# A change to a kernel

A Trainium2 kernel in raw Bass. Each change is traced through the code before it is run; then its result is given, and at the end why.

## The inputs

The reference program's inputs, by name, type and shape:

~~~text
L0_attn_query: float32 [2, 512, 256]
L0_attn_w_q: float32 [256, 2048]
L0_attn_b_q: float32 [2048]
L0_attn_w_k: float32 [256, 2048]
L0_attn_b_k: float32 [2048]
L0_attn_w_v: float32 [256, 2048]
L0_attn_b_v: float32 [2048]
L0_attn_w_o: float32 [2048, 256]
L0_attn_b_o: float32 [256]
L0_ffn_wg_router: float32 [32, 256]
L0_ffn_w_gate: float32 [32, 256, 176]
L0_ffn_w_up: float32 [32, 256, 176]
L0_ffn_w_down: float32 [32, 176, 256]
L0_ffn_ws_gate: float32 [256, 352]
L0_ffn_ws_up: float32 [256, 352]
L0_ffn_ws_down: float32 [352, 256]
L0_c: float32 [2, 256]
L0_wmod: float32 [256, 1536]
L1_attn_Wq: float32 [192, 256]
L1_attn_Wk: float32 [192, 256]
L1_attn_Wv: float32 [384, 256]
L1_attn_Wa: float32 [6, 256]
L1_attn_Wb: float32 [6, 256]
L1_attn_A_log: float32 [6]
L1_attn_dt_bias: float32 [6]
L1_attn_conv_q_w: float32 [192, 1, 4]
L1_attn_conv_k_w: float32 [192, 1, 4]
L1_attn_conv_v_w: float32 [384, 1, 4]
L1_attn_Wg: float32 [384, 256]
L1_attn_norm_w: float32 [64]
L1_attn_Wo: float32 [256, 384]
L1_ffn_gate_w: float32 [32, 256]
L1_ffn_w_gate_up: float32 [32, 256, 352]
L1_ffn_w_down: float32 [32, 176, 256]
L1_ffn_ws_gate_up: float32 [256, 704]
L1_ffn_ws_down: float32 [352, 256]
L1_c: float32 [2, 256]
L1_wmod: float32 [256, 1536]
~~~

## The kernel

This version passes the check below. Parts that the changes do not touch are left out, as marked.

~~~python
from contextlib import ExitStack, contextmanager
import numpy as np
import concourse.bass as bass
import concourse.mybir as mybir
F32 = mybir.dt.float32
# ... lines 6 to 11 stand in the diff
P = 128
B, T, D = 2, 512, 256
TOK = B * T
NT = TOK // P
TB = T // P
KT = D // P
NMOD = 6 * D
HEADS, HD = 16, 128
SCALE = float(HD) ** -0.5
E, TOPK, F = 32, 6, 176
FH = F // 2
FS = 2 * F
HOTS = 4
EARLY = 3
FS_CHUNKS = [(0, 128), (128, 128), (256, 96)]
CAP = [2 * (TOK * TOPK // E), 48]
GROUPS, GTOP = 8, 3
ROUTE_SCALE = 16.0
SLOTS = 384
SB = SLOTS // P
DH, DK, DV = 6, 32, 64
QKV = DH * (2 * DK + DV)
CH = 96
NCH = QKV // CH
TAPS = 4
LEVELS = [2, 4, 8, 16, 32, 64]
NEG = -1.0e30
CF = {}
_at = 0
for _n, _w in (("ident", P), ("after", P), ("upto", P), ("ones", DK), ("base0", E), ("base1", E),
               ("token", NT), ("lev", (len(LEVELS) + 1) * P)):
    CF[_n] = (_at, _at + _w)
    _at += _w
CF_W = _at
CB = {}
_at = 0
for _n, _w in (("ident", P), ("future", P), ("past", P), ("before", P), ("ones", P), ("iota", P)):
    CB[_n] = (_at, _at + _w)
    _at += _w
CB_W = _at
def constants():
    i = np.arange(P)
    cf = np.zeros((P, CF_W), np.float32)
    cf[:, slice(*CF["ident"])] = np.eye(P)
    cf[:, slice(*CF["after"])] = i[:, None] > i[None, :]
    cf[:, slice(*CF["upto"])] = i[:, None] <= i[None, :]
    cf[:, slice(*CF["ones"])] = 1.0
    for n in (0, 1):
        cf[:, slice(*CF[f"base{n}"])] = (np.arange(E) * CAP[n] - E * CAP[n])[None, :]
    cf[:, slice(*CF["token"])] = i[:, None] + P * np.arange(NT)[None, :]
    at = CF["lev"][0]
    for s in [1] + LEVELS:
        j, k = i[:, None], i[None, :]
        cf[:, at:at + P] = (j // (2 * s) == k // (2 * s)) & (j // s % 2 == 0) & (k // s % 2 == 1)
        at += P
    cb = np.zeros((P, CB_W), np.float32)
    cb[:, slice(*CB["ident"])] = np.eye(P)
    cb[:, slice(*CB["future"])] = np.where(i[None, :] > i[:, None], NEG, 0.0)
    cb[:, slice(*CB["past"])] = np.where(i[None, :] < i[:, None], NEG, 0.0)
    cb[:, slice(*CB["before"])] = i[:, None] < i[None, :]
    cb[:, slice(*CB["ones"])] = 1.0
    cb[:, slice(*CB["iota"])] = i[None, :]
    return cf, cb.astype(mybir.dt.np(BF16))
SEMS = []
@contextmanager
def stage(nc, *names, gathers=0):
    NAMES["stage"] = NAMES.get("stage", 0) + 1
    guards = [nc.semaphore(f"{n}_s{NAMES['stage']}") for n in names]
    sems = [g.__enter__() for g in guards]
    SEMS.append((gathers, guards, sems))
    yield sems
def renew(nc):
    with nc.Block() as block:
        @block.sync
        def _(sp):
            for n, _, sems in SEMS:
                for s in sems[n:]:
# ... lines 89 to 104 left out
class Modulation:
    NAMES = ["c_in", "silu_done", "rep_done", "rows_full", "rows_used"]
    FILLS = [(b, c) for b in range(B) for c in range(NMOD // 512)]
    def __init__(self, nc, k, ctx, sems, layer):
        self.nc, self.k, self.layer = nc, k, layer
        self.c_in, self.silu_done, self.rep_done, self.rows_full, self.rows_used = sems
# ... lines 111 to 117 left out
    def scalar_silu(self, act):
        act.wait_ge(self.c_in, 32)
        self.nc.scalar.activation(self.ct[:], self.ct[:], ACT.Silu).then_inc(self.silu_done, 1)
# ... lines 121 to 132 left out
    def scalar_rows(self, act):
        for n, (b, c) in enumerate(self.FILLS):
            act.wait_ge(self.rows_full, n + 1)
            self.nc.scalar.copy(self.k.mod[:, self.layer, b, 512 * c:512 * c + 512],
# ... lines 137 to 148 left out
class Norm:
    NAMES = ["moments", "root", "shaped", "scaled", "hT_full", "hT_used"]
    def __init__(self, nc, k, ctx, sems, layer, shift, banks):
        self.nc, self.k, self.layer, self.shift, self.banks = nc, k, layer, shift, banks
        self.moments, self.root, self.shaped, self.scaled, self.hT_full, self.hT_used = sems
# ... lines 154 to 156 left out
    def vector_moments(self, step, half):
# ... lines 158 to 164 left out
        s = slice(half * TB, (half + 1) * TB)
        v.tensor_scalar_add(self.rt[:, s], self.mv[:, s, 1], 1e-5).then_inc(self.moments, 1)
    def scalar_root(self, act, half):
        s = slice(half * TB, (half + 1) * TB)
        act.wait_ge(self.moments, half + 1)
        self.nc.scalar.activation(self.rt[:, s], self.rt[:, s], ACT.Sqrt).then_inc(self.root, 1)
    def vector_scale(self, dve, step, half):
        v, k = self.nc.vector, self.k
        s = slice(half * TB, (half + 1) * TB)
# ... lines 174 to 176 left out
        for t in tiles:
            last = v.tensor_scalar(k.h[:, t], k.x[:, t], self.mv[:, t, 0:1], self.rt[:, t:t + 1],
                                   ALU.subtract, ALU.mult)
# ... lines 180 to 194 left out
        for kt in range(KT):
# ... lines 196 to 202 left out
    def scalar_evacuate(self, act, half):
        for kt in range(KT):
            act.wait_ge(self.hT_full, half * KT + kt + 1)
            self.nc.scalar.copy(self.k.hT[:, kt, half * T:(half + 1) * T],
# ... lines 207 to 248 left out
def attention_stage(nc, k, attn):
    names = ["w0_in", "w1_in", "bias_in", "pj0_full", "pj1_full", "pj0_used", "pj1_used", "s_full", "max_done",
             "p_done", "sums_inv", "p_scaled", "t0_full", "t1_full", "t0_used", "t1_used", "o_full", "o_used"]
    with stage(nc, *names) as sems, ExitStack() as ctx:
        (w0_in, w1_in, bias_in, pj0_full, pj1_full, pj0_used, pj1_used, s_full, max_done, p_done, sums_inv,
         p_scaled, t0_full, t1_full, t0_used, t1_used, o_full, o_used) = sems
        w_in = [w0_in, w1_in]
        pj_full, pj_used = [pj0_full, pj1_full], [pj0_used, pj1_used]
        def sb(name, shape, dt=F32):
            return ctx.enter_context(sbuf(nc, name, shape, dt))
# ... lines 259 to 272 left out
        with nc.Block() as block:
            @block.sync
            def _(sp):
                sp.dma_start(bias[:], k.ins["b_qkv"]).then_inc(bias_in, 16)
                for h in range(2):
                    sp.dma_start(w[:, h], k.ins["w_qkv"][h]).then_inc(w_in[h], 16)
                def load(h, slot):
                    sp.wait_ge(pj_full[1], 3 * (h - 1))
                    sp.dma_start(w[:, slot], k.ins["w_qkv"][bass.ds(h, 1)].rearrange("o p a b c -> (o p) a b c")
                                 ).then_inc(w_in[slot], 16)
# ... lines 283 to 286 left out
            def _(pe):
                pe.wait_ge(bias_in, 16)
                fill = [0, 0]
                def project(h, slot, parts, banks=(0, 1)):
                    if "q" in parts:
                        pe.wait_ge(w_in[slot], 8 * (h - slot) + 16)
# ... lines 293 to 311 left out
                def scores(h, slot, b):
                    u = 2 * h + b
                    pe.wait_ge(pj_used[b], 3 * h + 2)
                    for n, tiles in enumerate(s_banks):
                        if not (isinstance(u, int) and u == 0):
                            pe.wait_ge(p_done, 3 * u + n - 2)
                        for q, col in tiles:
                            nk = (q + 1) * P
                            nc.tensor.matmul(k.ps[:, S0 + n, col:col + nk],
                                             qT[:, slot, b * T + q * P:b * T + (q + 1) * P],
                                             kT[:, slot, b * T:b * T + nk], start=True, stop=False)
                            last = nc.tensor.matmul(k.ps[:, S0 + n, col + nk - P:col + nk], k.identb, k.future,
# ... lines 324 to 381 left out
            def _(dve):
# ... lines 383 to 388 left out
                def maxima(h, b):
                    u = 2 * h + b
                    for n, tiles in enumerate(s_banks):
                        dve.wait_ge(s_full, 3 * u + n + 1)
                        for q, col in tiles:
                            last = nc.vector.tensor_reduce(nmax[:, b, q:q + 1], k.ps[:, S0 + n, col:col + (q + 1) * P],
# ... lines 395 to 416 left out
                dve.sem_inc(t0_used, 1)
# ... lines 418 to 437 left out
            def _(act):
# ... lines 439 to 444 left out
                def evac_v(h, slot, b):
                    act.wait_ge(pj_full[b], 3 * h + 3)
                    nc.scalar.copy(v[:, slot, b * TB:(b + 1) * TB].rearrange("p t d -> p (t d)"),
                                   k.ps[:, PJ + b, :]).then_inc(pj_used[b], 1)
                def exponentials(h, b):
# ... lines 450 to 452 left out
                    for n, tiles in enumerate(s_banks):
                        act.wait_ge(max_done, 3 * u + n + 1)
                        for q, col in tiles:
                            last = nc.scalar.activation(pr[:, b, at[q][0]:at[q][1]],
                                                        k.ps[:, S0 + n, col:col + (q + 1) * P], ACT.Exp,
                                                        bias=nmax[:, b, q:q + 1], accum_out=sums[:, b, q:q + 1])
                        last.then_inc(p_done, 1)
                def evac_t1(h, b):
                    act.wait_ge(t1_full, 2 * h + b + 1)
                    nc.scalar.copy(pt[:, b, 512:1024], k.ps[:, T0 + 1, :]).then_inc(t1_used, 1)
# ... lines 463 to 480 left out
                act.sem_inc(t1_used, 1)
                act.sem_inc(o_used, 1)
# ... lines 483 to 491 left out
class AttentionOut:
    NAMES = ["b_in", "y_full", "y_used"]
    def __init__(self, nc, k, ctx, sems, attn, wo):
        self.nc, self.k, self.attn, self.wo = nc, k, attn, wo
        self.b_in, self.y_full, self.y_used = sems
# ... lines 497 to 500 left out
    def tensor_tile(self, pe, t, bank):
# ... lines 502 to 509 left out
        last.then_inc(self.y_full, 1)
    def vector_tile(self, dve, step, t, bank):
# ... lines 512 to 514 left out
        dve.wait_ge(self.y_full, t + 1)
        step(v.tensor_tensor(y, k.ps[:, bank, 0:D], self.bo[:], ALU.add))
        dve.sem_inc(self.y_used, 1)
# ... lines 518 to 527 left out
class DeltaOut:
    NAMES = ["w_in", "n_in", "sq_done", "sum_done", "root_done", "w_done", "og_done", "t_full", "t_used", "y_full",
             "y_used"]
    NJ = DH * DV // P
    def __init__(self, nc, k, ctx, sems, gate, o_all):
        self.nc, self.k, self.gate, self.o_all = nc, k, gate, o_all
        (self.w_in, self.n_in, self.sq_done, self.sum_done, self.root_done, self.w_done, self.og_done, self.t_full,
         self.t_used, self.y_full, self.y_used) = sems
        def sb(name, shape):
            return ctx.enter_context(sbuf(nc, name, shape, F32))
# ... lines 538 to 543 left out
    def sync_loads(self, sp):
        sp.dma_start(self.wo[:], self.k.ins["w_o1"]).then_inc(self.w_in, 16)
        for i in range(P // DV):
            sp.dma_start(self.nw[i * DV:(i + 1) * DV, :], self.k.ins["norm_w"].unsqueeze(1)).then_inc(self.n_in, 16)
    def gpsimd_before(self, pool):
        g_ = self.nc.gpsimd
        for t in range(NT):
            g_.tensor_tensor(self.o_all[:, t], self.o_all[:, t], self.gate[:, t], ALU.mult).then_inc(self.sq_done, 1)
            pool.wait_ge(self.sq_done, 2 * t + 1)
            g_.tensor_tensor(self.sq[:, t], self.o_all[:, t], self.o_all[:, t], ALU.mult).then_inc(self.sq_done, 1)
    def vector_before(self, dve, step, half):
        v, ms = self.nc.vector, self.ms[:, half * TB:(half + 1) * TB]
        if half == 0:
            dve.wait_ge(self.w_in, 16)
# ... lines 558 to 573 left out
    def scalar_tile(self, act, t):
        act.wait_ge(self.t_full, t + 1)
        if t >= 2:
            act.wait_ge(self.y_full, t - 1)
        self.nc.scalar.copy(self.ogT[:, t % 2].rearrange("p j t -> p (j t)"),
# ... lines 579 to 587 left out
    def tensor_tile(self, pe, t, bank):
# ... lines 589 to 599 left out
        last.then_inc(self.y_full, 1)
    def vector_tile(self, dve, step, t, bank):
        v, k, y = self.nc.vector, self.k, self.y[:, t % 2]
        dve.wait_ge(self.y_full, t + 1)
        step(v.tensor_tensor(y, k.ps[:, bank, 0:D], k.mod[:, 1, t // TB, 2 * D:3 * D], ALU.mult))
        dve.sem_inc(self.y_used, 1)
        step(v.tensor_tensor(k.x[:, t], k.x[:, t], y, ALU.add))
def route_stage(nc, k, n, h_dram, Residual, *residual_buffers):
    cap, trash, na = CAP[n], E * CAP[n], E * CAP[n] // P
    HIT, OUT = 10.0, -1.0e4
    TAKEN, NONE = 3.0e38, -3.0e38
    names = ["w_in", "logits_full", "key_done", "exp_done", "sel_done", "place_full", "hot_b_done", "hot_a_done",
             "rhs_done", "hot_used", "dve_step", "ws_in", "gu_full", "gate_done", "act_done",
             "y_full", "y_done", "h_out"]
    with stage(nc, *names) as sems, stage(nc, *Norm.NAMES) as norm_sems, \
            stage(nc, *Residual.NAMES) as residual_sems, ExitStack() as ctx:
        (w_in, logits_full, key_done, exp_done, sel_done, place_full, hot_b_done, hot_a_done, rhs_done,
         hot_used, dve_step, ws_in, gu_full, gate_done, act_done, y_full, y_done, h_out) = sems
        def sb(name, shape, dt=F32):
            return ctx.enter_context(sbuf(nc, name, shape, dt))
# ... lines 620 to 641 left out
        wgu = sb("wsgu", [P, KT, 2, FS])
        wd = sb("wsd", [P, 3, D])
        gate = sb("sgate", [P, 2, T])
        up = sb("sup", [P, 2, T])
        ac = sb("sact", [P, 3, TOK])
        iota = k.cb[:, slice(*CB["iota"])]
        before, ones = k.cb[:, slice(*CB["before"])], k.cb[:, slice(*CB["ones"])]
        LOGITS, TABLE, GUB, YB = 0, 1, 2, 6
# ... lines 650 to 652 left out
        with nc.Block() as block:
            @block.sync
            def _(sp):
                residual.sync_loads(sp)
                sp.dma_start(wr[:], k.ins[f"router{n}"]).then_inc(w_in, 16)
                sp.dma_start(wgu[:], k.ins[f"ws_gu{n}"]).then_inc(ws_in, 16)
                for c, (at, w) in enumerate(FS_CHUNKS):
                    sp.dma_start(wd[0:w, c], k.ins[f"ws_down{n}"][at:at + w, :]).then_inc(ws_in, 16)
# ... lines 661 to 664 left out
            def _(pe):
                def shared_gate_up(m):
                    half, c, at, w = units[m]
                    if m >= 2:
                        pe.wait_ge(gate_done, m - 1)
                    for gu in range(2):
                        for kt in range(KT):
                            last = nc.tensor.matmul(k.ps[0:w, GUB + 2 * (m % 2) + gu, :], wgu[:, kt, gu, at:at + w],
                                                    k.hT[:, kt, half * T:(half + 1) * T],
                                                    start=kt == 0, stop=kt == KT - 1)
                    last.then_inc(gu_full, 1)
                def shared_down(t):
                    pe.wait_ge(act_done, 3 * (t // TB + 1))
                    if t < 2:
                        pe.wait_ge(residual.y_used, NT)
                    else:
                        pe.wait_ge(y_done, t - 1)
                    for c, (at, w) in enumerate(FS_CHUNKS):
                        last = nc.tensor.matmul(k.ps[:, YB + t % 2, 0:D], ac[0:w, c, t * P:(t + 1) * P], wd[0:w, c],
                                                start=c == 0, stop=c == 2)
                    last.then_inc(y_full, 1)
                for t in range(NT):
                    residual.tensor_tile(pe, t, YB + t % 2)
# ... lines 688 to 695 left out
                pe.wait_ge(w_in, 16)
# ... lines 697 to 721 left out
            def _(act):
                def shared_act(m):
                    half, c, at, w = units[m]
                    act.wait_ge(gu_full, m + 1)
                    if m >= 2:
                        act.wait_ge(act_done, m - 1)
                    nc.scalar.copy(up[0:w, m % 2], k.ps[0:w, GUB + 2 * (m % 2) + 1, :])
                    nc.scalar.activation(gate[0:w, m % 2], k.ps[0:w, GUB + 2 * (m % 2), :], ACT.Silu
                                         ).then_inc(gate_done, 1)
# ... lines 731 to 745 left out
                for t in range(NT):
                    act.wait_ge(y_full, t + 1)
                    nc.scalar.copy(k.sh[:, t], k.ps[:, YB + t % 2, 0:D]).then_inc(y_done, 1)
# ... lines 749 to 755 left out
            def _(pool):
# ... lines 757 to 759 left out
                for m, (half, c, at, w) in enumerate(units):
                    pool.wait_ge(gate_done, m + 1)
                    nc.gpsimd.tensor_tensor(ac[0:w, c, half * T:(half + 1) * T], gate[0:w, m % 2], up[0:w, m % 2],
                                            ALU.mult).then_inc(act_done, 1)
            @block.vector
            def _(dve):
# ... lines 766 to 771 left out
                for half in range(2):
                    for t in range(half * TB, (half + 1) * TB):
                        residual.vector_tile(dve, step, t, YB + t % 2)
# ... lines 775 to 777 left out
                step(v.tensor_copy(lg[:], k.ps[:, LOGITS, 0:NT * E].rearrange("p (t e) -> p t e", e=E)))
                if n == 1:
                    step(v.tensor_reduce(gx[:, :, 0:GROUPS], lg[:].rearrange("p t (g e) -> p t g e", g=GROUPS),
                                         axis=X, op=ALU.max))
                    for t in range(NT):
                        last = v.max(gm[:, t], gx[:, t, 0:GROUPS])
                    step(last)
                    step(v.memset(gm[:, :, GTOP:8], NONE))
                    for t in range(NT):
                        last = v.match_replace(gx[:, t], gm[:, t], gx[:, t], TAKEN)
                    step(last)
                    step(v.tensor_scalar(gx[:], gx[:], 1.0e38, None, ALU.is_ge))
                    step(v.tensor_tensor(lg[:].rearrange("p t (g e) -> p t g e", g=GROUPS),
                                         lg[:].rearrange("p t (g e) -> p t g e", g=GROUPS),
                                         gx[:, :, 0:GROUPS].unsqueeze(3).broadcast_to([P, NT, GROUPS, E // GROUPS]),
                                         ALU.mult))
                step(v.tensor_reduce(mx[:], lg[:], axis=X, op=ALU.max))
                step(v.tensor_tensor(lg[:], lg[:], mx[:].unsqueeze(2).broadcast_to([P, NT, E]), ALU.subtract))
                v.tensor_scalar_max(key[:, :, 0:E], lg[:], -88.0).then_inc(key_done, 1)
                dve.wait_ge(key_done, 1)
                for t in range(NT):
                    last = v.max(m8[:, t], key[:, t, 0:E])
                step(last)
                step(v.memset(m8[:, :, TOPK:8], OUT))
                for t in range(NT):
                    last = v.match_replace(rep[:, t], m8[:, t], key[:, t], HIT)
                step(last)
                step(v.tensor_scalar(sel[:], rep[:, :, 0:E], HIT / 2, None, ALU.is_ge))
                v.tensor_copy(selb[:], sel[:]).then_inc(sel_done, 1)
                dve.wait_ge(exp_done, 1)
                step(v.tensor_reduce(z[:], ex[:], axis=X, op=ALU.add))
                step(v.reciprocal(z[:], z[:]))
                step(v.tensor_tensor(ex[:], ex[:], z[:].unsqueeze(2).broadcast_to([P, NT, E]), ALU.mult))
                step(v.tensor_tensor(ex[:], ex[:], sel[:], ALU.mult))
                if n == 0:
                    step(v.tensor_reduce(z[:], ex[:], axis=X, op=ALU.add))
                    step(v.tensor_scalar_add(z[:], z[:], 1e-20))
                    step(v.reciprocal(z[:], z[:]))
                    step(v.tensor_tensor(ex[:], ex[:], z[:].unsqueeze(2).broadcast_to([P, NT, E]), ALU.mult))
                else:
                    step(v.tensor_scalar(ex[:], ex[:], ROUTE_SCALE, None, ALU.mult))
                dve.wait_ge(place_full, 1)
                place = k.ps[:, LOGITS, 0:NT * E].rearrange("p (t e) -> p t e", e=E)
                base = k.cf[:, slice(*CF[f"base{n}"])].unsqueeze(1).broadcast_to([P, NT, E])
                step(v.tensor_scalar(valid[:], place, float(cap), None, ALU.is_lt))
                step(v.tensor_tensor(ex[:], ex[:], valid[:], ALU.mult))
                step(v.tensor_tensor(sv[:], place, base, ALU.add))
                step(v.tensor_tensor(sv[:], sv[:], valid[:], ALU.mult))
                step(v.scalar_tensor_tensor(sv[:], sv[:], float(trash + 1), sel[:], ALU.add, ALU.mult))
                step(v.tensor_scalar_add(sv[:], sv[:], -1.0))
                for t in range(NT):
                    last = v.max(s8[:, t], sv[:, t])
                step(last)
                top = s8[:, :, 0:TOPK]
                step(v.tensor_scalar(ai[:], top, -63.5, 1.0 / P, ALU.add, ALU.mult))
                step(v.tensor_copy(af[:], ai[:]))
                step(v.scalar_tensor_tensor(bf[:], af[:], -float(P), top, ALU.mult, ALU.add))
                for t in range(NT):
                    if t >= HOTS:
                        dve.wait_ge(hot_used, t - HOTS + 1)
                        dve.wait_ge(rhs_done, t - HOTS + 1)
                    v.tensor_tensor(hot_a[:, t % HOTS], iota[:, 0:na].unsqueeze(1).broadcast_to([P, TOPK, na]),
                                    af[:, t].unsqueeze(2).broadcast_to([P, TOPK, na]), ALU.is_equal
                                    ).then_inc(hot_a_done, 1)
                    v.tensor_tensor(hot_b[:, t % HOTS], iota.unsqueeze(1).broadcast_to([P, TOPK, P]),
                                    bf[:, t].unsqueeze(2).broadcast_to([P, TOPK, P]), ALU.is_equal
                                    ).then_inc(hot_b_done, 1)
                step(v.tensor_copy(k.slot[:], top))
                step(v.tensor_tensor(eq[:], sv[:].unsqueeze(2).broadcast_to([P, NT, TOPK, E]),
                                     top.unsqueeze(3).broadcast_to([P, NT, TOPK, E]), ALU.is_equal))
                step(v.tensor_tensor(eq[:], eq[:], ex[:].unsqueeze(2).broadcast_to([P, NT, TOPK, E]), ALU.mult))
# ... lines 849 to 857 stand in the diff
    WS = 4
# ... lines 859 to 884 stand in the diff
                def load(e, slot):
                    sp.dma_start(wgu[:, slot], k.ins[f"w_gu{n}"][bass.ds(e, 1)]
                                 .rearrange("o p a b c -> (o p) a b c")).then_inc(w_in[slot], 16)
                    sp.dma_start(wd[:, slot], k.ins[f"w_down{n}"][bass.ds(e, 1)]
                                 .rearrange("o p a b -> (o p) a b")).then_inc(w_in[slot], 16)
                for e in range(WS):
# ... lines 891 to 897 stand in the diff
                nc.gpsimd.memset(zero[:], 0.0).then_inc(zero_done, 1)
                def gather(g, slot):
                    nc.gpsimd.tensor_copy(ids[:, slot], k.table[:, bass.ds(g * SB, SB)]).then_inc(ids_done, 1)
                    pool.wait_ge(ids_done, g + 1)
                    pool.sem_inc(ids_seen, 1)
                    for s in range(SB):
                        nc.gpsimd.indirect_dma_start(
                            out=xe[:, slot, s], out_offset=None, in_=h_dram,
                            in_offset=bass.IndirectOffsetOnAxis(ap=ids[:, slot, s:s + 1], axis=0),
                        ).then_inc(x_in[slot], 16)
                for g in range(XS):
# ... lines 909 to 949 stand in the diff
                        transpose(turn, i + 2)
                    if per > 1 and i == U - 1:
                        if not last:
                            transpose(turn, GU)
                        down(turn, i)
                    if not (last and i == U - 1):
                        gate_up(turn, i + 1)
                    if not (per > 1 and i == U - 1):
                        down(turn, i)
                for j in range(XS):
                    transpose(0, j)
                gate_up(0, 0)
                with pe.Fori(0, turns - 1) as turn:
                    for i in range(U):
                        step(turn, i, False)
                for i in range(U):
                    step(turns - 1, i, True)
            @block.scalar
            def _(act):
                def output(turn, i):
                    e, slot = turn * U + i, i % 2
# ... lines 971 to 993 stand in the diff
                    if per > 1 and i == U - 1 and not last:
                        slots_on_chip(turn, GU)
# ... lines 996 to 1002 stand in the diff
                    for i in range(U):
                        step(turn, i, False)
                for i in range(U):
                    step(turns - 1, i, True)
                for s in y_out:
                    act.wait_ge(s, 16 + 16 * E // 2)
# ... lines 1009 to 1023 stand in the diff
                    if per > 1 and i == U - 1 and not last:
# ... lines 1025 to 1031 stand in the diff
                    for i in range(U):
                        step(turn, i, False)
                for i in range(U):
                    step(turns - 1, i, True)
class Combine:
    NAMES = ["g0_in", "g1_in", "g2_in", "g3_in", "tile_done"]
    BUFS = 4
    def __init__(self, nc, k, ctx, sems, n, y_dram):
        self.nc, self.k, self.n, self.y_dram = nc, k, n, y_dram
        self.g_in, self.tile_done = sems[:self.BUFS], sems[self.BUFS]
        self.rows = ctx.enter_context(sbuf(nc, "rows", [P, self.BUFS, TOPK, D], F32))
        self.acc = ctx.enter_context(sbuf(nc, "acc", [P, 2, D], F32))
    def gpsimd_tile(self, pool, t):
        if t >= self.BUFS:
            pool.wait_ge(self.tile_done, t - self.BUFS + 1)
        for c in range(TOPK):
            self.nc.gpsimd.indirect_dma_start(
                out=self.rows[:, t % self.BUFS, c], out_offset=None, in_=self.y_dram,
                in_offset=bass.IndirectOffsetOnAxis(ap=self.k.slot[:, t, c:c + 1], axis=0),
            ).then_inc(self.g_in[t % self.BUFS], 16)
    def vector_tile(self, dve, step, t):
        v, k, acc = self.nc.vector, self.k, self.acc[:, t % 2]
        dve.wait_ge(self.g_in[t % self.BUFS], 16 * TOPK * (t // self.BUFS + 1))
        for c in range(TOPK):
            step(v.scalar_tensor_tensor(acc, self.rows[:, t % self.BUFS, c], k.wk[:, t, c:c + 1],
                                        k.sh[:, t] if c == 0 else acc, ALU.mult, ALU.add))
        step(v.tensor_tensor(acc, acc, k.mod[:, self.n, t // TB, 5 * D:6 * D], ALU.mult))
        step(v.tensor_tensor(k.x[:, t], k.x[:, t], acc, ALU.add))
        dve.sem_inc(self.tile_done, 1)
def last_stage(nc, k, y_dram, out):
    with stage(nc, *Combine.NAMES, gathers=Combine.BUFS) as sems, stage(nc, "dve_step", "out_done") as (
            dve_step, out_done), ExitStack() as ctx:
        combine = Combine(nc, k, ctx, sems, 1, y_dram)
        with nc.Block() as block:
            @block.gpsimd
            def _(pool):
                for t in range(NT):
                    combine.gpsimd_tile(pool, t)
            @block.vector
            def _(dve):
                step = Steps(dve, dve_step)
                for t in range(NT):
                    combine.vector_tile(dve, step, t)
            @block.sync
            def _(sp):
                for t in range(NT):
                    sp.wait_ge(combine.tile_done, t + 1)
                    sp.dma_start(out[:, t], k.x[:, t]).then_inc(out_done, 16)
                sp.wait_ge(out_done, 16 * NT)
SK, SKB, SQ, SQG, SKBG, SKE, SVB = range(7)
def delta_project_stage(nc, k, y_dram, qkv, gate, g, scl, tot):
    names = ["w_in", "v_in", "ab_full", "x0_full", "x1_full", "x0_used", "x1_used", "tap_done", "conv_done", "t_full", "t_used",
             "gate_full", "gate_used", "abs_done", "exp_done", "sig_done", "sq_done", "root_done", "g_done",
             "cum_full", "cum_done", "dve_step"]
    with stage(nc, *names) as sems, stage(nc, *Combine.NAMES, gathers=Combine.BUFS) as combine_sems, \
            stage(nc, *Modulation.NAMES) as mod_sems, stage(nc, *Norm.NAMES) as norm_sems, ExitStack() as ctx:
        (w_in, v_in, ab_full, x0_full, x1_full, x0_used, x1_used, tap_done, conv_done, t_full, t_used, gate_full, gate_used,
         abs_done, exp_done, sig_done, sq_done, root_done, g_done, cum_full, cum_done, dve_step) = sems
        x_full, x_used = [x0_full, x1_full], [x0_used, x1_used]
        def sb(name, shape, dt=F32):
            return ctx.enter_context(sbuf(nc, name, shape, dt))
        NGAB = DH * DV + 2 * DH
        wq = sb("wq", [P, KT, QKV])
        wg = sb("wg", [P, KT, NGAB])
        cw = sb("cw", [CH, NCH, TAPS])
        al = sb("al", [P, 2, DH])
        cv = sb("cv", [CH, 2, T])
        ab = sb("ab", [P, NT, 2 * DH])
        xa = sb("xa", [P, NT, DH])
        u = sb("u", [P, NT, DH])
        s = sb("s", [P, NT, DH])
        s2 = sb("s2", [P, NT, DH])
# ... lines 1104 to 1111 left out
        with nc.Block() as block:
            @block.sync
            def _(sp):
                sp.dma_start(wg[:], k.ins["w_gab"]).then_inc(w_in, 16)
                sp.dma_start(wq[:], k.ins["w_qkv1"]).then_inc(w_in, 16)
# ... lines 1117 to 1120 left out
            def _(pe):
# ... lines 1122 to 1145 left out
                pe.wait_ge(w_in, 32)
# ... lines 1147 to 1168 left out
                nc.tensor.matmul(k.ps[:, CUM, 0:n], k.cf[:, slice(*CF["upto"])], gf, start=True, stop=True)
                nc.tensor.matmul(k.ps[:, CUM, n:2 * n], k.cf[:, slice(*CF["after"])], gf, start=True, stop=True)
                nc.tensor.matmul(k.ps[0:DK, CUM, 2 * n:3 * n], k.cf[:, slice(*CF["ones"])], gf,
# ... lines 1172 to 1180 left out
            def _(act):
# ... lines 1182 to 1188 left out
                def convolved(m):
                    b, c = divmod(m, NCH)
                    act.wait_ge(t_full, m + 1)
                    nc.scalar.activation(qkv[:, b * TB:(b + 1) * TB, c * CH:(c + 1) * CH],
                                         k.ps[:, TBK + m % 2, 0:TB * CH].rearrange("p (t c) -> p t c", c=CH),
                                         ACT.Silu).then_inc(t_used, 1)
# ... lines 1195 to 1198 left out
                for half in range(2):
# ... lines 1200 to 1202 left out
                    for m in range(half * NCH, (half + 1) * NCH):
# ... lines 1204 to 1206 left out
                        if m % 2:
                            t = m // 2
                            act.wait_ge(gate_full, t + 1)
                            nc.scalar.activation(gate[:, t], k.ps[:, GB + t % 2, 0:DH * DV], ACT.Silu
# ... lines 1211 to 1226 left out
            def _(dve):
                step = Steps(dve, dve_step)
                v = nc.vector
                def convolve(m):
# ... lines 1231 to 1240 left out
                    dve.sem_inc(x_used[m % 2], 1)
# ... lines 1242 to 1293 left out
def delta_stage(nc, k, qkv, g, scl, tot, o_all):
# ... lines 1295 to 1303 left out
    with stage(nc, *names) as sems, ExitStack() as ctx:
        per = len(names) // B
        (l_full, l_used, r_full, r_used, prep_done, decay_done, y_done, lev_done, pool_step, s_step, s_zero) = (
            [sems[b * per + i] for b in range(B)] for i in range(per))
        def sb(name, shape, dt=F32):
            return [ctx.enter_context(sbuf(nc, f"{name}{b}", shape, dt)) for b in range(B)]
# ... lines 1310 to 1337 left out
        with nc.Block() as block:
            @block.gpsimd
            def _(pool):
# ... lines 1341 to 1362 left out
                def first(c, b):
# ... lines 1364 to 1367 left out
                    g_.tensor_tensor(y, k.identf.unsqueeze(1).broadcast_to([P, DH, P]), y,
                                     ALU.subtract).then_inc(y_done[b], 1)
# ... lines 1370 to 1383 left out
            def _(pe):
# ... lines 1385 to 1399 left out
                with pe.Fori(0, TB) as c:
# ... lines 1401 to 1406 left out
                    for b in range(B):
                        pe.wait_ge(decay_done[b], c + 1)
                        left_free(c, b, L_D)
                        for h in range(DH):
                            nc.tensor.matmul(at_head(b, 0, h), gs[b][:, h], k.cf[:, slice(*CF["upto"])],
                                             start=True, stop=False)
                            last = nc.tensor.matmul(at_head(b, 0, h), k.identb, k.cb[:, slice(*CB["past"])],
# ... lines 1414 to 1428 left out
                    for b in range(B):
                        right_free(c, b, R_X0)
                        pe.wait_ge(y_done[b], c + 1)
# ... lines 1432 to 1486 left out
            def _(act):
# ... lines 1488 to 1493 left out
                for b in range(B):
                    act.sem_inc(l_used[b], 1)
                    act.sem_inc(r_used[b], 1)
# ... lines 1497 to 1516 left out
            def _(dve):
                v = nc.vector
                with dve.Fori(0, TB) as c:
                    for b in range(B):
                        dve.wait_ge(l_used[b], c * NLF + 1)
                        gt = g[:, bass.ds(c + b * TB, 1)].rearrange("p o h -> p (o h)").unsqueeze(2)
                        v.tensor_tensor(gs[b], k.cf[:, slice(*CF["after"])].unsqueeze(1).broadcast_to([P, DH, P]),
# ... lines 1524 to 1531 left out
                    for i in range(NL):
                        for b in range(B):
                            if i < NL - 1:
                                dve.wait_ge(r_full[b], c * NRF + R_XP + i + 1)
                                v.tensor_tensor(xx[b][:], xx[b][:], pair(b, 1), ALU.subtract).then_inc(r_used[b], 1)
                            dve.wait_ge(l_full[b], c * NLF + L_P + 2 * i + 2)
                            v.tensor_tensor(yy[b][:], yy[b][:], pair(b, 0), ALU.subtract).then_inc(l_used[b], 1)
                    for b in range(B):
                        dve.wait_ge(r_full[b], c * NRF + R_DELTA + 1)
                        v.tensor_tensor(de[b][:].rearrange("p (a h) d -> p a h d", a=2), w1[b][:, :, :, 0:DV],
                                        k.ps[:, bank(b, 1), 0:DH * DV].rearrange("p (a h d) -> p a h d", a=2, d=DV),
                                        ALU.subtract).then_inc(r_used[b], 1)
# ... lines 1544 to 1554 left out
def build(nc, ins, out):
# ... lines 1556 to 1560 left out
    with ctx:
        def sb(name, shape, dt=F32):
            return ctx.enter_context(sbuf(nc, name, shape, dt))
        k.ps = ctx.enter_context(nc.psum_tensor("ps", [P, 8, 512], F32))
# ... lines 1565 to 1570 left out
        k.identf = k.cf[:, slice(*CF["ident"])]
        k.identb = k.cb[:, slice(*CB["ident"])]
        k.future = k.cb[:, slice(*CB["future"])]
        k.sh = sb("sh", [P, NT, D])
        k.slot = sb("slot", [P, NT, TOPK], I32)
# ... lines 1576 to 1592 left out
        with ExitStack() as scope:
            def buf(name, shape):
                return scope.enter_context(sbuf(nc, name, shape))
            gate = buf("gate_act", [P, NT, DH * DV])
# ... lines 1597 to 1600 left out
            with sbuf(nc, "qkv", [P, NT, QKV]) as qkv:
                delta_project_stage(nc, k, y_dram[0], qkv, gate, g, scl, tot)
                delta_stage(nc, k, qkv, g, scl, tot, o_all)
            route_stage(nc, k, 1, h_dram, DeltaOut, gate, o_all)
# ... lines 1605 to 1607 left out
def layouts(a):
    g = {name: np.asarray(v) for name, v in a.items()}
    def rows(m, p=P):
# ... lines 1611 to 1613 left out
    o["x"] = rows(g["L0_attn_query"].reshape(TOK, D))
    for n in (0, 1):
        o[f"c{n}"] = rows(g[f"L{n}_c"].T)
        o[f"wmod{n}"] = rows(g[f"L{n}_wmod"])
# ... lines 1618 to 1620 left out
    o["w_o"] = rows(g["L0_attn_w_o"])
    o["b_o"] = g["L0_attn_b_o"]
    o["router0"] = rows(g["L0_ffn_wg_router"].T)
    o["router1"] = rows(g["L1_ffn_gate_w"].T)
    gu0 = np.stack([g["L0_ffn_w_gate"], g["L0_ffn_w_up"]], 2)
    gu1 = g["L1_ffn_w_gate_up"].reshape(E, D, 2, F)
    for n, gu in ((0, gu0), (1, gu1)):
        o[f"w_gu{n}"] = np.ascontiguousarray(gu.reshape(E, KT, P, 2, F).transpose(0, 2, 1, 3, 4))
        wd = g[f"L{n}_ffn_w_down"]
        o[f"w_down{n}"] = np.ascontiguousarray(wd.reshape(E, 2, FH, D).transpose(0, 2, 1, 3))
        o[f"ws_down{n}"] = g[f"L{n}_ffn_ws_down"]
    o["ws_gu0"] = rows(np.stack([g["L0_ffn_ws_gate"], g["L0_ffn_ws_up"]], 1))
    o["ws_gu1"] = rows(g["L1_ffn_ws_gate_up"].reshape(D, 2, FS))
    o["w_qkv1"] = rows(np.concatenate([g["L1_attn_Wq"], g["L1_attn_Wk"], g["L1_attn_Wv"]]).T)
    o["w_gab"] = rows(np.concatenate([g["L1_attn_Wg"], g["L1_attn_Wa"], g["L1_attn_Wb"]]).T)
    conv = np.concatenate([g["L1_attn_conv_q_w"], g["L1_attn_conv_k_w"], g["L1_attn_conv_v_w"]])[:, 0]
    o["conv"] = rows(conv, CH)
    o["A_log"], o["dt_bias"], o["norm_w"] = g["L1_attn_A_log"], g["L1_attn_dt_bias"], g["L1_attn_norm_w"]
    o["w_o1"] = rows(g["L1_attn_Wo"].T)
# ... lines 1640 to 1652 left out
~~~

## The check

Each version is built for the chip and then run in the instruction-level simulator with its race detector on. The run must end, and the outputs must be finite and agree with the reference within bounds. A version can fail by a data race, a semaphore race, a deadlock, NaN or inf, wrong values, a read of memory that it has not written, or a refusal by the build. The simulator fills memory that was never written with NaN and refuses most reads of bytes that still belong to an earlier tile.

## Change 1, to the kernel above

~~~diff
--- before.py
+++ after.py
@@ -6,6 +6,7 @@
 BF16 = mybir.dt.bfloat16
 F16 = mybir.dt.float16
 I32 = mybir.dt.int32
+F32R = mybir.dt.float32r
 ALU = mybir.AluOpType
 ACT = mybir.ActivationFunctionType
 X = mybir.AxisListType.X
@@ -849,9 +850,14 @@
                 step(v.tensor_reduce(k.wk[:], eq[:], axis=X, op=ALU.add))
                 dve.wait_ge(hot_used, NT)
                 step(v.tensor_copy(k.table[:, 0:na], k.ps[:, TABLE, 0:na]))
+def split_product(nc, out, lhsT, rhs, start, stop):
+    nc.tensor.matmul(out, lhsT[0], rhs[0], start=start, stop=False)
+    nc.tensor.matmul(out, lhsT[0], rhs[1], start=False, stop=False)
+    return nc.tensor.matmul(out, lhsT[1], rhs[0], start=False, stop=stop)
 def expert_stage(nc, k, n, h_dram, y_dram):
     cap = CAP[n]
     per = SLOTS // cap
+    split = per == 1
     U = max(4, per)
     GU = U // per
     XS = min(2, GU)
@@ -859,26 +865,40 @@
     nb = -(-cap // P)
     rows = min(cap, P)
     turns = E // U
-    names = ["x0_in", "x1_in", "w0_in", "w1_in", "w2_in", "w3_in", "ids_done", "xT0_full", "xT1_full", "xT0_used",
-             "xT1_used", "gu_full", "gate_done", "act_done", "y_full", "y_done", "y0_out", "y1_out", "zero_done", "zero_out",
-             "ids_seen"]
+    names = ["x0_in", "x1_in", "w0_in", "w1_in", "w2_in", "w3_in", "ids_done", "ids_seen", "xT_full", "xT_high",
+             "xT0_used", "xT1_used", "w_high", "w_used", "gu_full", "gate_done", "prod_done", "ac_high", "act_done",
+             "y_full", "y_done", "y0_out", "y1_out", "zero_done", "zero_out"]
     with stage(nc, *names, gathers=2) as sems, ExitStack() as ctx:
-        (x0_in, x1_in, w0_in, w1_in, w2_in, w3_in, ids_done, xT0_full, xT1_full, xT0_used, xT1_used, gu_full,
-         gate_done, act_done, y_full, y_done, y0_out, y1_out, zero_done, zero_out, ids_seen) = sems
+        (x0_in, x1_in, w0_in, w1_in, w2_in, w3_in, ids_done, ids_seen, xT_full, xT_high, xT0_used, xT1_used, w_high,
+         w_used, gu_full, gate_done, prod_done, ac_high, act_done, y_full, y_done, y0_out, y1_out, zero_done,
+         zero_out) = sems
         w_in, x_in, y_out = [w0_in, w1_in, w2_in, w3_in], [x0_in, x1_in], [y0_out, y1_out]
-        xT_full, xT_used = [xT0_full, xT1_full], [xT0_used, xT1_used]
+        xT_used = [xT0_used] if split else [xT0_used, xT1_used]
         def sb(name, shape, dt=F32):
             return ctx.enter_context(sbuf(nc, name, shape, dt))
         wgu = sb("wgu", [P, WS, KT, 2, F])
         wd = sb("wd", [FH, WS, 2, D])
         ids = sb("ids", [P, XS, SB], I32)
         xe = sb("xe", [P, XS, SB, D])
-        xT = sb("xT", [P, XS, KT, SLOTS])
-        gate = sb("gate", [FH, 2, cap])
-        ac = sb("ac", [FH, 2, 2, cap])
+        gate = sb("gate", [FH, 2, 2, cap])
+        if split:
+            wgu_s = sb("wgu_s", [P, 2, 2, KT, 2, F], F32R)
+            wd_s = sb("wd_s", [FH, 2, 2, 2, D], F32R)
+            xT_s = sb("xT_s", [P, XS, 2, KT, SLOTS], F32R)
+            prod = sb("prod", [FH, 2, cap])
+            ac_s = sb("ac_s", [FH, 2, 2, 2, cap], F32R)
+        else:
+            xT = sb("xT", [P, XS, KT, SLOTS])
+            ac = sb("ac", [FH, 2, 2, cap])
         ye = sb("ye", [P, 2, nb, D])
         zero = sb("zero", [1, D])
         XT, GUB, YB = 0, 2, 6
+        Y_AHEAD = 1 if split else 2
+        A_AHEAD = 1 if split else 2
+        def gate_up_at(i, gu, p=slice(0, FH)):
+            if split:
+                return k.ps[p, GUB + 2 * gu:GUB + 2 * gu + 2, 0:cap]
+            return k.ps[p, GUB + i % 4, 2 * gu * cap:2 * (gu + 1) * cap].rearrange("p (f c) -> p f c", f=2)
         with nc.Block() as block:
             @block.sync
             def _(sp):
@@ -891,7 +911,7 @@
                     load(e, e)
                 with sp.Fori(1, E // WS) as turn:
                     for s in range(WS):
-                        sp.wait_ge(y_full, WS * turn + (s - WS + 1))
+                        sp.wait_ge(w_used if split else y_full, WS * turn + (s - WS + 1))
                         load(WS * turn + s, s)
             @block.gpsimd
             def _(pool):
@@ -909,41 +929,56 @@
                     gather(g, g)
                 with pool.Fori(1, E // per // XS) as turn:
                     for s in range(XS):
-                        pool.wait_ge(xT_full[1], XS * turn + (s - XS + 1))
+                        pool.wait_ge(xT_full, XS * turn + (s - XS + 1))
                         gather(XS * turn + s, s)
             @block.tensor
             def _(pe):
                 def transpose(turn, j):
                     g, slot = turn * GU + j, j % XS
                     pe.wait_ge(x_in[slot], turn * (16 * SB * GU // XS) + 16 * SB * (j // XS + 1))
+                    for used in xT_used:
+                        pe.wait_ge(used, g + 1)
                     for kt in range(KT):
-                        pe.wait_ge(xT_used[kt], g + 1)
                         for s in range(SB):
                             last = nc.tensor.transpose(k.ps[:, XT + kt, s * P:(s + 1) * P],
                                                        xe[:, slot, s, kt * P:(kt + 1) * P], k.identf)
-                        last.then_inc(xT_full[kt], 1)
+                    last.then_inc(xT_full, 1)
                 def gate_up(turn, i):
                     g, slot, col = turn * GU + i // per, (i // per) % XS, (i % per) * cap
-                    pe.wait_ge(w_in[i % WS], turn * (32 * U // WS) + 32 * (i // WS + 1))
-                    for kt in range(KT):
-                        pe.wait_ge(xT_used[kt], g + 2)
-                    pe.wait_ge(act_done, turn * U + i + 1)
+                    if split:
+                        pe.wait_ge(w_used, turn * U + i + 1)
+                        pe.wait_ge(prod_done, turn * U + i + 1)
+                    else:
+                        pe.wait_ge(w_in[i % WS], turn * (32 * U // WS) + 32 * (i // WS + 1))
+                    for used in xT_used:
+                        pe.wait_ge(used, g + 2)
                     for gu in range(2):
                         for f in range(2):
+                            out, fs = gate_up_at(i, gu)[:, f], slice(f * FH, (f + 1) * FH)
                             for kt in range(KT):
-                                last = nc.tensor.matmul(k.ps[0:FH, GUB + 2 * gu + f, 0:cap],
-                                                        wgu[:, i % WS, kt, gu, f * FH:(f + 1) * FH],
-                                                        xT[:, slot, kt, col:col + cap],
-                                                        start=kt == 0, stop=kt == KT - 1)
+                                if split:
+                                    last = split_product(nc, out, [wgu_s[:, i % 2, part, kt, gu, fs] for part in range(2)],
+                                                         [xT_s[:, slot, part, kt] for part in range(2)],
+                                                         kt == 0, kt == KT - 1)
+                                else:
+                                    last = nc.tensor.matmul(out, wgu[:, i % WS, kt, gu, fs],
+                                                            xT[:, slot, kt, col:col + cap],
+                                                            start=kt == 0, stop=kt == KT - 1)
                     last.then_inc(gu_full, 1)
                 def down(turn, i):
-                    pe.wait_ge(act_done, turn * U + i + 2)
+                    pe.wait_ge(act_done, turn * U + i + A_AHEAD + 1)
                     pe.wait_ge(y_done, turn * U + i + 1)
                     for s in range(nb):
+                        out, cs = k.ps[0:rows, YB + s // 2, (s % 2) * D:(s % 2 + 1) * D], slice(s * P, s * P + rows)
+                        if not split:
+                            out = k.ps[0:rows, YB + i % 2, 0:D]
                         for f in range(2):
-                            last = nc.tensor.matmul(k.ps[0:rows, YB + s // 2, (s % 2) * D:(s % 2 + 1) * D],
-                                                    ac[:, i % 2, f, s * P:s * P + rows], wd[:, i % WS, f],
-                                                    start=f == 0, stop=f == 1)
+                            if split:
+                                last = split_product(nc, out, [ac_s[:, i % 2, part, f, cs] for part in range(2)],
+                                                     [wd_s[:, i % 2, part, f] for part in range(2)], f == 0, f == 1)
+                            else:
+                                last = nc.tensor.matmul(out, ac[:, i % 2, f, cs], wd[:, i % WS, f],
+                                                        start=f == 0, stop=f == 1)
                     last.then_inc(y_full, 1)
                 def step(turn, i, last):
                     if per == 1 and not (last and i + 2 >= U):
@@ -971,23 +1006,39 @@
                     act.wait_ge(y_out[slot], turn * (8 * U) + 16 * (i // 2 + 1))
                     act.wait_ge(y_full, e + 1)
                     yf = ye[0:rows, slot].rearrange("p b d -> p (b d)")
-                    pf = k.ps[0:rows, YB:YB + 2, :].rearrange("p b d -> p (b d)")
-                    nc.scalar.copy(yf, pf[:, 0:nb * D]).then_inc(y_done, 1)
-                    act.wait_ge(y_done, e + 2)
+                    if split:
+                        pf = k.ps[0:rows, YB:YB + 2, :].rearrange("p b d -> p (b d)")[:, 0:nb * D]
+                    else:
+                        pf = k.ps[0:rows, YB + i % 2, 0:D]
+                    nc.scalar.copy(yf, pf).then_inc(y_done, 1)
+                    act.wait_ge(y_done, e + Y_AHEAD + 1)
                     act.dma_start(y_dram[bass.ds(e * cap, cap), :].rearrange("(s p) d -> p s d", p=rows),
                                   ye[0:rows, slot]).then_inc(y_out[slot], 16)
                 act.wait_ge(zero_done, 1)
                 act.dma_start(y_dram[E * cap:E * cap + 1, :], zero[:]).then_inc(zero_out, 16)
-                act.sem_inc(xT_used[1], 1)
-                act.sem_inc(y_done, 1)
+                act.sem_inc(y_done, Y_AHEAD)
                 for s in y_out:
                     act.sem_inc(s, 16)
+                if not split:
+                    act.sem_inc(xT1_used, 1)
                 def slots_on_chip(turn, j):
-                    act.wait_ge(xT_full[1], turn * GU + j + 1)
-                    nc.scalar.copy(xT[:, j % XS, 1], k.ps[:, XT + 1, 0:SLOTS]).then_inc(xT_used[1], 1)
+                    act.wait_ge(xT_full, turn * GU + j + 1)
+                    if split:
+                        nc.scalar.copy(xT_s[:, j % XS, 0], k.ps[:, XT:XT + 2, 0:SLOTS]).then_inc(xT_high, 1)
+                    else:
+                        nc.scalar.copy(xT[:, j % XS, 1], k.ps[:, XT + 1, 0:SLOTS]).then_inc(xT1_used, 1)
+                def weights_high(turn, i):
+                    act.wait_ge(w_in[i % WS], turn * (32 * U // WS) + 32 * (i // WS + 1))
+                    nc.scalar.copy(wgu_s[:, i % 2, 0], wgu[:, i % WS])
+                    nc.scalar.copy(wd_s[:, i % 2, 0], wd[:, i % WS]).then_inc(w_high, 1)
                 def gate_of(turn, i):
                     act.wait_ge(gu_full, turn * U + i + 1)
-                    nc.scalar.activation(gate[:], k.ps[0:FH, GUB:GUB + 2, 0:cap], ACT.Silu).then_inc(gate_done, 1)
+                    if not split:
+                        act.wait_ge(act_done, turn * U + i + 1)
+                    nc.scalar.activation(gate[:, i % 2], gate_up_at(i, 0), ACT.Silu).then_inc(gate_done, 1)
+                    if split:
+                        act.wait_ge(prod_done, turn * U + i + 2)
+                        nc.scalar.copy(ac_s[:, i % 2, 0], prod[:]).then_inc(ac_high, 1)
                 def step(turn, i, last):
                     if per == 1 and not (last and i + 2 >= U):
                         slots_on_chip(turn, i + 2)
@@ -996,7 +1047,11 @@
                     if not (last and i == U - 1):
                         gate_of(turn, i + 1)
                     output(turn, i)
+                    if split and not (last and i + 2 >= U):
+                        weights_high(turn, i + 2)
                 for j in range(XS):
+                    if split:
+                        weights_high(0, j)
                     slots_on_chip(0, j)
                 gate_of(0, 0)
                 with act.Fori(0, turns - 1) as turn:
@@ -1009,15 +1064,33 @@
                 act.wait_ge(zero_out, 16)
             @block.vector
             def _(dve):
-                dve.sem_inc(xT_used[0], 1)
-                dve.sem_inc(act_done, 1)
+                v = nc.vector
+                dve.sem_inc(xT0_used, 1)
+                if split:
+                    dve.sem_inc(prod_done, 1)
+                dve.sem_inc(act_done, A_AHEAD)
+                def low(out, whole, high):
+                    return v.tensor_tensor(out, whole, high.bitcast(F32), ALU.subtract)
                 def slots_on_chip(turn, j):
-                    dve.wait_ge(xT_full[0], turn * GU + j + 1)
-                    nc.vector.tensor_copy(xT[:, j % XS, 0], k.ps[:, XT, 0:SLOTS]).then_inc(xT_used[0], 1)
+                    if split:
+                        dve.wait_ge(xT_high, turn * GU + j + 1)
+                        low(xT_s[:, j % XS, 1], k.ps[:, XT:XT + 2, 0:SLOTS], xT_s[:, j % XS, 0]).then_inc(xT0_used, 1)
+                    else:
+                        dve.wait_ge(xT_full, turn * GU + j + 1)
+                        v.tensor_copy(xT[:, j % XS, 0], k.ps[:, XT, 0:SLOTS]).then_inc(xT0_used, 1)
+                def weights_low(turn, i):
+                    dve.wait_ge(w_high, turn * U + i + 1)
+                    low(wgu_s[:, i % 2, 1], wgu[:, i % WS], wgu_s[:, i % 2, 0])
+                    low(wd_s[:, i % 2, 1], wd[:, i % WS], wd_s[:, i % 2, 0]).then_inc(w_used, 1)
                 def act_of(turn, i):
                     dve.wait_ge(gate_done, turn * U + i + 1)
-                    nc.vector.tensor_tensor(ac[:, i % 2], gate[:], k.ps[0:FH, GUB + 2:GUB + 4, 0:cap],
-                                            ALU.mult).then_inc(act_done, 1)
+                    if split:
+                        dve.wait_ge(act_done, turn * U + i + 1)
+                        v.tensor_tensor(prod[:], gate[:, i % 2], gate_up_at(i, 1), ALU.mult).then_inc(prod_done, 1)
+                        dve.wait_ge(ac_high, turn * U + i + 1)
+                        low(ac_s[:, i % 2, 1], prod[:], ac_s[:, i % 2, 0]).then_inc(act_done, 1)
+                    else:
+                        v.tensor_tensor(ac[:, i % 2], gate[:, i % 2], gate_up_at(i, 1), ALU.mult).then_inc(act_done, 1)
                 def step(turn, i, last):
                     if per == 1 and not (last and i + 2 >= U):
                         slots_on_chip(turn, i + 2)
@@ -1025,7 +1098,11 @@
                         slots_on_chip(turn, GU)
                     if not (last and i == U - 1):
                         act_of(turn, i + 1)
+                    if split and not (last and i + 2 >= U):
+                        weights_low(turn, i + 2)
                 for j in range(XS):
+                    if split:
+                        weights_low(0, j)
                     slots_on_chip(0, j)
                 act_of(0, 0)
                 with dve.Fori(0, turns - 1) as turn:
~~~

### Trace

**Step 1, the hunks in order.**
- F32R is added.
- `split_product` is added: three matmuls into one PSUM group.
- `split = per == 1`. CAP[0] = 2·192 = 384, so stage 0 has per 1, U 4, GU 4, XS 2, nb 3, rows 128, 8 turns, and splits. CAP[1] = 48, so stage 1 has per 8, U 8, GU 1, XS 1, nb 1, rows 48, 4 turns, and does not.
- Semaphores: one `xT_full`; new `xT_high`, `w_high`, `w_used`, `prod_done`, `ac_high`.
- Buffers: `gate` doubled; `wgu_s`, `wd_s`, `xT_s`, `prod`, `ac_s` in the split case.
- `gate_up_at`: banks 2-3 and 4-5 when split, otherwise one bank 2 + i%4.
- The sync, pool, PE, scalar and vector bodies follow these names.

**Step 2, space and names.** Stage 0 grows by 3072 (gate) + 11264 + 8192 + 6144 + 3072 + 6144 = 37888 bytes per partition. The stage's buffers come to roughly 85 KB against about 208 KiB usable. The printed resident buffers (`sh`, constants, modulation rows) are tens of KB; the full total cannot be formed, but nothing points near the limit. Four semaphores are added per expert stage. The renewal calls are in left-out lines; the first two names stay `x0_in`, `x1_in`, so `gathers=2` still names the right ones.

**Step 3, split transposes.** `transpose(g)` waits `xT0_used >= g + 1`. DVE starts it at 1 and increments it once per `low(xT_s...)`. ACT waits `xT_full >= g + 1`, reads banks 0-1, and increments `xT_high`; DVE waits `xT_high >= g + 1`, then reads the same banks. Do ACT and DVE collide on them? No: DVE starts after ACT's copy completes. Transpose 1 needs 2, which means DVE's low 0 is done, and ACT's read before it. `gate_up(0)` needs `xT0_used >= 2`, so both parts are written.

Slot reuse: ACT writes slot 0 for g = 2 after `xT_full >= 3`. PE issues `gate_up(0)` before `transpose(2)`, and the Trainium skill's TensorE page says matmuls complete in program order. The old reads are over. The gather for g = 2 waits `xT_full >= 1`, which is transpose 0, both halves, since only the last instruction increments.

**Step 4, split weights.** Load of expert 4 waits `w_used >= 1`: ACT's copy and DVE's subtraction of expert 0 are complete. The increment is on the second of two DVE instructions; the queue is FIFO and the first precedes it. ACT's `weights_high(0, 4)` (slot 0 of two, `w_in[0] >= 64`) comes in turn 0, step 2 as `i + 2 = 4`, after `output(2)`, which waited `y_full >= 3`. Expert 2, the slot's last user, is therefore finished in both `gate_up` and `down`. DVE's low part waits `w_high >= 5`, so inherits that order. DVE's earlier read of the high part came before `w_used` 3, before `gate_up(2)`. Last trip: i = 2, 3 of the last turn skip the call, so 32 splits serve 32 experts. `w_in` meets exactly 32 per load, and the next load cannot begin before the wait passed.

**Step 5, split product and activation.** `prod_done` and `act_done` start at 1.

| act | wait | satisfied by |
|---|---|---|
| gate_up(0) | prod_done 1 | initial |
| act_of(0) | act_done 1 | initial |
| copy to `ac_s[0,0]` | prod_done 2 | product 0 |
| low 0 | ac_high 1 | that copy |
| down(0) | act_done 2 | low 0 |
| gate_up(1) | prod_done 2 | product 0 |

Can DVE read `prod` stale on its own engine? The VectorE page warns that DRAIN does not cover such a read; `dve.wait_ge(ac_high, ...)` follows ACT's wait for the product's completion, so it does not. Can product 1 overwrite `prod` too early? `act_done >= 2` is low 0, which follows ACT's copy.

`ac_s[i % 2]` reuse at i = 2: ACT's `gate_of(2)` is in step 1, after `output(0)` of step 0 waited `y_full >= 1`, so `down(0)` has read it. `gate[0]` reuse at 2 follows ACT's own wait for product 0. `gate_up(1)` overwrites banks 2-5 only after product 0, which follows Silu 0. No shared bank remains.

**Step 6, deadlock in the split stage.** Step i: PE does transpose(i+2), gate_up(i+1), down(i). gate_up(i+1) wants weights_low(i+1), issued by DVE in step i-1 or the prologue, and product i, also step i-1. down(i) wants low i, likewise earlier. ACT's gate_of(i+1) waits product i+1, which DVE produces from `gate_done` without needing anything later from ACT. `output(i)` waits down(i), which depends on earlier work. weights_high(i+2) needs a load released by `w_used` for i-2. The order closes without a cycle; the prologue has weights, slots, weights, slots on both engines.

**Step 7, stage 1 banks.** `gate_up` lost its `act_done` wait when not split. What protects bank 2 + i%4? At i = 4, `down(2)` sits ahead of it on PE and waits `act_done >= 2 + 2 + 1 = 5`; initial 2 plus three products means act_of(2) is done. Bank 2's reader was act_of(0), already done. At i = 8 (step 7), down(7) precedes it, stronger still. Each group in the bank starts after the previous group's stop, so clearing the bits leaves finished data.

ACT's Silu and DVE's product use the same bank in sequence through `gate_done`; ACT's next Silu uses another bank. `gate[0]` at i = 2: `act_done >= 3` is act_of(0). `ac[0]` at i = 2: gate_done 3 follows gate_up(2), issued after down(0). All ordered.

**Step 8, stage 1 outputs.** `y_done` starts at 2; down(2) waits 3, output(0) done, bank 6 free. The store waits `e + 3`, its own copy. Columns 0:256 of 48 rows match `ye`. Transposes wait on both `xT_used`; slot 0 is rewritten after `transpose(turn, 1)`, which follows gate_up(7) on PE.

**Step 9, legality and values.** Matmul operands are both F32R with 88 or 128 stationary columns, moving 384 or 256, each output inside one bank. Down's column halves hold 256 each in bank 6, then bank 7. DVE takes one PSUM input at most, and its SBUF inputs both start in quadrant 0. High and low parts are written as F32R by ACT and DVE; high·high + high·low + low·high drops only low·low, which is small. The Trainium skill does not say how F32R rounds, nor bar ACT or DVE from writing it. `high.bitcast(F32)` keeps four bytes per element.

**Step 10, weighing.** No fault was found in order, counts or shapes. The riskiest new access is the unguarded `gate_up` of stage 1 into a rotating bank, closed by `pe.wait_ge(act_done, turn * U + i + A_AHEAD + 1)` in the earlier `down`. What remains is a build rule on F32R that no page prints. The forecast is a pass.

Verdict before the run: it passes the check (chance of passing: 83 in 100).

### Result

The version passed the check.

## Why change 1 passed

A near version failed with a data race:

~~~text
RaceCondition: Single-core race (core 0)
WRITE(prod) without proper synchronization with prior op READ(prod) which is DVE instruction #437, but this WRITE is only synchronized with DVE instructions through #436.
Prior Instruction I-2844 : DVE TensorTensor wait:S[ac_high_s8]>=1 out=[dt.float32r@ac_s_set+768:[[3072, 88], [1, 768]]] in=[dt.float32@prod_set:[[768, 88], [1, 768]], dt.float32@ac_s_set:[[3072, 88], [1, 768]]] op=AluOpType.subtract  update:S[act_done_s8]++1
[cut]
~~~

From that version to this one:

~~~diff
--- before.py
+++ after.py
@@ -895,5 +895,5 @@
         XT, GUB, YB = 0, 2, 6
         Y_AHEAD = 1 if split else 2
-        A_AHEAD = 0 if split else 2
+        A_AHEAD = 1 if split else 2
         def gate_up_at(i, gu, p=slice(0, FH)):
             if split:
@@ -1069,6 +1069,5 @@
                 if split:
                     dve.sem_inc(prod_done, 1)
-                else:
-                    dve.sem_inc(act_done, A_AHEAD)
+                dve.sem_inc(act_done, A_AHEAD)
                 def low(out, whole, high):
                     return v.tensor_tensor(out, whole, high.bitcast(F32), ALU.subtract)
@@ -1087,4 +1086,5 @@
                     dve.wait_ge(gate_done, turn * U + i + 1)
                     if split:
+                        dve.wait_ge(act_done, turn * U + i + 1)
                         v.tensor_tensor(prod[:], gate[:, i % 2], gate_up_at(i, 1), ALU.mult).then_inc(prod_done, 1)
                         dve.wait_ge(ac_high, turn * U + i + 1)
~~~

The easiest place to break is `prod`, a single buffer used for every expert. In `act_of`, DVE writes `prod`; in `gate_of`, ACT copies it into `ac_s[:, i % 2, 0]`; and DVE's `low` in `act_of` then reads `prod` again. The next product overwrites the same bytes.

The line that keeps this right is `dve.wait_ge(act_done, turn * U + i + 1)` ahead of the product. `dve.sem_inc(act_done, A_AHEAD)` starts the count at 1, so product 1 waits for 2. Only the increment on `low` 0 supplies that. `low` 0 itself waits `ac_high`, so ACT's read is over too. `down` shifts by the same amount: `down(0)` waits for 2.

The near version had `A_AHEAD = 0` and no such wait. Its message names the unprotected read: `I-2844`, the subtraction waiting `S[ac_high_s8]>=1` and updating `act_done_s8`, which is `low` 0. The later write is not printed in full; it is likely product 1, ordered only "through #436", likely product 0. `gate_done` leads back, through `gu_full` and `prod_done`, to the product but not to the `low` after it.

The deciding rule comes from the message: the checker wants proper synchronization between a DVE read and a later DVE write of the same bytes, here the wait on `act_done`. What the near version does on a chip is not run.

The trace in hindsight. The forecast was right. Step 5 decided it: "Can product 1 overwrite `prod` too early? `act_done >= 2` is low 0, which follows ACT's copy." Recounted, the 2 is the initial 1 plus the increment of `low` 0, and the near version's message confirms that this is the edge that matters. Step 10 ranked another access, the stage 1 `gate_up`, as riskiest; that choice is not contradicted.



The result settles, for the build and the simulator, the doubts of step 9 over F32R operands and rounding, and of step 2 over space. Step 2 rested on left-out lines for the full space total and for the renewal calls.

To carry over. When a change adds a single scratch buffer that one engine writes, another copies and the first reads again, check that the next write waits on the increment of the last read, not only on the other engine's progress, and that the semaphore's starting value makes the count name that read.
